# A change to a kernel

A Trainium2 kernel in raw Bass. Each change is traced through the code before it is run; then its result is given, and at the end why.

## The inputs

From the reference program:

~~~python
kernel_name = 'mk_prb_d2_jaxref_r8_0c3c84'
~~~

The reference program's inputs, by name, type and shape:

~~~text
L0_attn_x: float32 [8, 512, 128]
L0_attn_Q: float32 [64, 128, 16]
L0_attn_K: float32 [64, 128, 16]
L0_attn_V: float32 [64, 128, 16]
L0_attn_W: float32 [128, 64, 16]
L0_ffn_router_weight: float32 [32, 128]
L0_ffn_e_score_bias: float32 [32]
L0_ffn_gate_up_proj: float32 [32, 128, 128]
L0_ffn_down_proj: float32 [32, 128, 64]
L0_ffn_shared_gate_w: float32 [128, 128]
L0_ffn_shared_up_w: float32 [128, 128]
L0_ffn_shared_down_w: float32 [128, 128]
L1_attn_norm_w: float32 [128]
L1_attn_Wq: float32 [128, 128]
L1_attn_Wk: float32 [128, 64]
L1_attn_Wv: float32 [128, 64]
L1_attn_Wo: float32 [128, 128]
L1_attn_gate: float32 []
L1_attn_log_temperature: float32 []
L1_ffn_qweights: int32 [6, 128, 128]
L1_ffn_scales: float32 [6, 128, 8]
L1_ffn_biases: float32 [6, 128]
L1_ffn_lora_a: float32 [6, 32, 128]
L1_ffn_lora_b: float32 [6, 128, 32]
L1_ffn_ln_gamma: float32 [3, 128]
L1_ffn_ln_beta: float32 [3, 128]
~~~

## The kernel

This version passes the check below. Parts that the changes do not touch are left out, as marked.

~~~python
from contextlib import ExitStack
import concourse.bass as bass
from concourse import mybir
F32 = mybir.dt.float32
F32R = mybir.dt.float32r
BF16 = mybir.dt.bfloat16
I32 = mybir.dt.int32
U32 = mybir.dt.uint32
ACT = mybir.ActivationFunctionType
ALU = mybir.AluOpType
AX = mybir.AxisListType.X
P = 128
B, T, D = 8, 512, 128
TILES = T // P
H0, DQ = 16, 64
PAIRS = H0 // 2
E, I, TOPK = 32, 64, 6
UNITS = 1 + E // 2
H1, KV1, HD1 = 4, 2, 32
QKV1 = (H1 + 2 * KV1) * HD1
R, GROUP, NLIN = 32, 16, 6
BLOCKS = NLIN // 2
EPS = 1e-5
EPS_RMS = 1e-6
EPS_L2 = 1e-12
NORM_MIN = 1e-12
NEG = -1e30
GONE = -3e38
TAKEN = 3e38
SCALE0 = (DQ / D) / DQ
OUT0 = 1.0 / H0
G = 4
ROUNDS0 = B * PAIRS
TT = B * TILES
LNS = 1 + BLOCKS
STEPS = BLOCKS * G
CHUNKS = [[(0, 3, 0)], [(1, 3, 0)], [(0, 2, 0), (0, 0, 384)], [(1, 2, 0), (1, 0, 384)], [(0, 1, 0)], [(1, 1, 0)]]
NCH = len(CHUNKS)
SLOT = {3: 0, 2: 1, 0: 2, 1: 3}
PROB = {3: 0, 2: 512, 0: 896, 1: 1024}
HALF = 1280
def split_matmul(nc, out, lhs, rhs, start, stop, **kw):
    (lh, ll), (rh, rl) = lhs, rhs
    nc.tensor.matmul(out, lh, rh, start=start, stop=False, **kw)
    nc.tensor.matmul(out, lh, rl, start=False, stop=False, **kw)
    return nc.tensor.matmul(out, ll, rh, start=False, stop=stop, **kw)
class Chain:
    def __init__(self, eng, sem, base):
        self.eng, self.sem, self.base, self.n = eng, sem, base, 0
    def step(self, ins):
        ins.then_inc(self.sem, 1)
        self.n += 1
        self.eng.wait_ge(self.sem, self.base + self.n)
        return self
def build(nc, a, out_dram):
    with ExitStack() as ctx:
        def sb(name, shape, dt=F32):
            return ctx.enter_context(nc.sbuf_tensor(name, shape, dt))
        def sem(name):
            return ctx.enter_context(nc.semaphore(name))
        x_all = sb("x_all", [P, B, TILES, D])
        wraw = sb("wraw", [P, UNITS, 2 * P])
        wqkv_raw = wraw[:, 0:12, :].rearrange("p u n -> p (u n)")
        wqkv_hi = sb("wqkv_hi", [P, 3, PAIRS, P], F32R)
        wqkv_lo = sb("wqkv_lo", [P, 3, PAIRS, P], F32R)
        gu_hi = sb("gu_hi", [P, UNITS, 2 * P], F32R)
        gu_lo = sb("gu_lo", [P, UNITS, 2 * P], F32R)
# ... lines 68 to 70 left out
        ebias = sb("ebias", [P, E])
# ... lines 72 to 76 left out
        lin = sb("lin", [P, NLIN, D])
# ... lines 78 to 93 left out
        xn = sb("xn", [P, TILES, D])
        xt_hi = sb("xt_hi", [P, T], F32R)
        xt_lo = sb("xt_lo", [P, T], F32R)
        wst_hi = sb("wst_hi", [P, 2, P], F32R)
        wst_lo = sb("wst_lo", [P, 2, P], F32R)
        wv_hi = sb("wv_hi", [P, P], F32R)
        wv_lo = sb("wv_lo", [P, P], F32R)
        qk_hi = sb("qk_hi", [P, 2, T], F32R)
        qk_lo = sb("qk_lo", [P, 2, T], F32R)
        v0 = sb("v0", [P, TILES, P])
# ... lines 104 to 109 left out
        comb3 = sb("comb3", [P, TT, P], BF16)
# ... lines 111 to 113 left out
        rsmall = sb("rsmall", [P, 2, TT])
        top8 = sb("top8", [P, TT, 8])
# ... lines 116 to 118 left out
        flat_pt = pt[:, :, :, :, :].rearrange("p h j t q -> p (h j t q)")
        flat_yt = yt[:, :, :].rearrange("p n t -> p (n t)")
        qw = probs[:, 0:NLIN * D].rearrange("p (n d) -> p n d", n=NLIN).bitcast(I32)
        qs = probs[:, HALF:HALF + NLIN * D].rearrange("p (n d) -> p n d", n=NLIN)
        logits, rl, rexp, comb = (flat_yt[:, n * TT * E:(n + 1) * TT * E].rearrange("p (t e) -> p t e", e=E) for n in range(4))
        logits_b = logits.rearrange("p (b t) e -> p b t e", t=TILES)
        xn_setup = [flat_pt[:, s * T:(s + 1) * T].rearrange("p (t d) -> p t d", t=TILES) for s in range(2)]
        xt_setup = [flat_pt[:, (2 + s) * T:(3 + s) * T] for s in range(2)]
        corr = flat_pt[:, 4 * T:4 * T + TT * (E + 2)].rearrange("p (t e) -> p t e", e=E + 2)
        left = flat_pt[:, 0:TT * (E + 2)].rearrange("p (t e) -> p t e", e=E + 2)
        sg = probs[:, 0:2 * T].rearrange("p (s t) -> p s t", s=2)
        hm = probs[:, 2 * T:4 * T].rearrange("p (s t) -> p s t", s=2)
        room = [gu_hi[:, :, :].bitcast(F32).rearrange("p u n -> p (u n)"), gu_lo[:, :, :].bitcast(F32).rearrange("p u n -> p (u n)"),
                flat_yt, wraw[:, :, :].rearrange("p u n -> p (u n)")]
        def rows(v):
            return v.rearrange("p (t n) -> p t n", t=TILES)
# ... lines 135 to 141 left out
        QK = (H1 + KV1) * HD1
# ... lines 143 to 145 left out
        psum = ctx.enter_context(nc.psum_tensor("psum", [P, 8, 512], F32))
        bank = [psum[:, i, :] for i in range(8)]
        score_bank = bank[0:3]
        turn_bank = bank[3:5]
        Q0, Q1, Y = bank[5], bank[6], bank[7]
        ACC = Y
        UNIT_BANKS = [bank[0:3], [bank[3], bank[4], bank[6]]]
        x_loaded = sem("x_loaded")
        qkvw_loaded = sem("qkvw_loaded")
        guw_loaded = sem("guw_loaded")
        w_loaded = sem("w_loaded")
        const_ready = sem("const_ready")
        pool_setup = sem("pool_setup")
        hi_setup = sem("hi_setup")
        lo_setup = sem("lo_setup")
        xt_copied = sem("xt_copied")
        dve_setup = sem("dve_setup")
        act_setup = sem("act_setup")
        lora_done = sem("lora_done")
        dve_chain = sem("dve_chain")
        var_ready = sem("var_ready")
        rstd_ready = sem("rstd_ready")
        row_ready = sem("row_ready")
# ... lines 169 to 172 left out
        rl_ready = sem("rl_ready")
        rexp_done = sem("rexp_done")
        comb_ready = sem("comb_ready")
        combt_done = sem("combt_done")
        combt_ready = sem("combt_ready")
        wst_ready = sem("wst_ready")
        wv_ready = sem("wv_ready")
        qk_done = sem("qk_done")
        qk_hi_ready = sem("qk_hi_ready")
        qk_lo_ready = sem("qk_lo_ready")
        v_done = sem("v_done")
        v_ready = sem("v_ready")
        scored = sem("scored")
        max_ready = sem("max_ready")
        exp_done = sem("exp_done")
# ... lines 188 to 223 left out
        def wait_alone(eng, s, value):
            eng.wait_ge(s, value)
            eng.sem_inc(waits_over, 1)
        x_v = a["x"].rearrange("b (t p) d -> b p t d", p=P)
        out_v = out_dram.rearrange("b (t p) d -> b p t d", p=P)
        GROUPS = B // G
        X_LOADS = 16 * (B + 1)
# ... lines 231 to 254 left out
        W_LOADS = 16 * len(small_loads)
        @block.gpsimd
        def _(pool):
# ... lines 258 to 285 left out
            def stage_qk(n, p):
                pool.tensor_copy(wst_hi[:, :, :], wqkv_hi[:, 0:2, p, :]).then_inc(wst_ready, 1)
                pool.tensor_copy(wst_lo[:, :, :], wqkv_lo[:, 0:2, p, :]).then_inc(wst_ready, 1)
# ... lines 289 to 296 left out
            def stage_gu(n, u, s):
                pool.tensor_copy(gst_hi[:, s, :], gu_hi[:, u, :]).then_inc(gst_ready, 1)
                pool.tensor_copy(gst_lo[:, s, :], gu_lo[:, u, :]).then_inc(gst_ready, 1)
            def stage_first(b):
                stage_qk(b * PAIRS, 0)
                wait_alone(pool, qk_done, (b * PAIRS + 1) * 2)
                stage_qk(b * PAIRS + 1, 1)
            def first_layer(b):
                with pool.Fori(0, PAIRS - 2) as p:
                    divide_by_sums(b * PAIRS + p)
                    wait_alone(pool, qk_done, (b * PAIRS + p) * 2 + 4)
                    stage_qk(b * PAIRS + p + 2, p + 2)
                for s in range(2):
                    divide_by_sums(b * PAIRS + PAIRS - 2 + s)
                    stage_gu(b * UNITS + s, s, s)
                wait_alone(pool, gu_done, b * UNITS + 1)
                stage_gu(b * UNITS + 2, 2, 0)
                with pool.Fori(0, (UNITS - 3) // 2) as i:
                    for s in range(2):
                        wait_alone(pool, gu_done, b * UNITS + i * 2 + s + 2)
                        stage_gu(b * UNITS + i * 2 + s + 3, i * 2 + (s + 3), (s + 1) % 2)
            pool.wait_ge(lo_setup, 2)
            pool.wait_ge(hi_setup, 2)
            stage_first(0)
            with pool.Fori(0, B - 1) as b:
                first_layer(b)
                stage_first(b + 1)
# ... lines 324 to 326 left out
                def inv_sqrt(n, g):
                    pool.wait_ge(var_ready, q * LNS * G + n + 2)
                    s = slice(g * TILES, (g + 1) * TILES)
                    pool.tensor_tensor(rstd[:, s], var[:, s], mhalf[:, s], ALU.pow).then_inc(rstd_ready, 1)
# ... lines 331 to 348 left out
        def _(act):
# ... lines 350 to 353 left out
            with act.Fori(0, B // 2) as i:
                for s in range(2):
                    act.wait_ge(tr_done, i * 2 + s + 1)
                    act.activation(xt_setup[s], bank[s], ACT.Copy).then_inc(xt_copied, 1)
            act.wait_ge(guw_loaded, 16)
            act.activation(gu_hi[:, :, :], wraw[:, :, :], ACT.Copy).then_inc(hi_setup, 1)
            act.wait_ge(rl_ready, 1)
            act.activation(rexp, rl, ACT.Exp).then_inc(rexp_done, 1)
            act.wait_ge(w_loaded, W_LOADS)
            act.activation(w_out0[:, :, :], w_out0[:, :, :], ACT.Copy, scale=OUT0).then_inc(act_setup, 1)
            act.activation(wqkv1[:, :], wqkv1[:, :], ACT.Copy, scale=norm_w[:, 0:1]).then_inc(act_setup, 1)
            act.activation(wo1[:, :], wo1[:, :], ACT.Copy, scale=gate1[:, 0:1]).then_inc(act_setup, 1)
            act.activation(temp1[:, 1:2], temp1[:, 0:1], ACT.Exp).then_inc(act_setup, 1)
            def copy_xt(n):
                act.wait_ge(tr_done, n + (B + 1))
                act.activation(xt_hi[:, :], Q0, ACT.Copy).then_inc(xt_hi_ready, 1)
            def stage_v(p):
                act.activation(wv_hi[:, :], wqkv_hi[:, 2, p, :], ACT.Copy).then_inc(wv_ready, 1)
                act.activation(wv_lo[:, :], wqkv_lo[:, 2, p, :], ACT.Copy).then_inc(wv_ready, 1)
            def exps(rnd, middle=None):
                for c in range(NCH):
                    act.wait_ge(max_ready, rnd * NCH + c + 1)
                    for h, t, o in CHUNKS[c]:
                        w = P * (t + 1)
                        s = slice(SLOT[t], SLOT[t] + 1)
                        last = act.activation(probs[:, h * HALF + PROB[t]:h * HALF + PROB[t] + w], score_bank[c % 3][:, o:o + w],
                                              ACT.Exp, bias=mneg[:, h, s], accum_out=rsum[:, h, s])
                    last.then_inc(exp_done, 1)
                    if c == 2 and middle is not None:
                        middle()
            def values(n, p):
                copy_v(n)
                stage_v(p)
            def copy_v(n):
                act.wait_ge(v_done, n + 1)
                act.activation(v0[:, :, :].rearrange("p t n -> p (t n)"), Q0, ACT.Copy).then_inc(v_ready, 1)
            def split_qk(n, scale):
                act.wait_ge(qk_done, n * 2 + 1)
                act.activation(qk_hi[:, 0, :], Q0, ACT.Copy, scale=scale).then_inc(qk_hi_ready, 1)
                act.wait_ge(qk_done, n * 2 + 2)
                act.activation(qk_hi[:, 1, :], Q1, ACT.Copy).then_inc(qk_hi_ready, 1)
            def copy_y(n, dst):
                act.wait_ge(y_done, n + 1)
                act.activation(dst, Y, ACT.Copy).then_inc(y_ready, 1)
            def silu(n, s, wait_buffer):
                act.wait_ge(gu_done, n + 1)
                if wait_buffer:
                    act.wait_ge(hm_ready, n - 1)
                act.activation(sg[:, s, :], UNIT_BANKS[s][0], ACT.Silu).then_inc(silu_done, 1)
            def store_rows(n, src):
                act.activation(x_all[:, n, :, :].rearrange("p t d -> p (t d)"), src, ACT.Copy).then_inc(rows_ready, 1)
            def first_pair(b):
                copy_xt(b)
                split_qk(b * PAIRS, SCALE0)
                act.wait_ge(combt_done, b + 1)
                act.activation(combt[:, :], bank[4].bitcast(BF16)[:, 0:T], ACT.Copy).then_inc(combt_ready, 1)
                stage_v(0)
                exps(b * PAIRS)
                split_qk(b * PAIRS + 1, SCALE0)
            def first_layer(b):
                with act.Fori(0, PAIRS - 2) as p:
                    pair = b * PAIRS + p
                    exps(pair + 1, lambda: values(pair, p + 1))
                    split_qk(pair + 2, SCALE0)
                    copy_y(pair, yt[:, p, :])
                pair = b * PAIRS + PAIRS - 1
                exps(pair, lambda: values(pair - 1, PAIRS - 1))
                copy_y(pair - 1, yt[:, PAIRS - 2, :])
                copy_v(pair)
                act.wait_ge(turned, pair * NCH + NCH)
                silu(b * UNITS, 0, False)
                copy_y(pair, yt[:, PAIRS - 1, :])
                silu(b * UNITS + 1, 1, False)
                silu(b * UNITS + 2, 0, True)
                with act.Fori(0, (UNITS - 3) // 2) as i:
                    for s in range(2):
                        silu(b * UNITS + i * 2 + (s + 3), (s + 1) % 2, True)
            def take_rows(b):
                act.wait_ge(acc_done, b + 1)
                store_rows(b, ACC)
            first_pair(0)
            with act.Fori(0, B - 1) as b:
                first_layer(b)
                first_pair(b + 1)
                take_rows(b)
            first_layer(B - 1)
            take_rows(B - 1)
# ... lines 441 to 455 left out
                def take_ffn(g):
                    act.wait_ge(ffn_done, n0 + g + 1)
                    act.activation(xn1[g].rearrange("p t d -> p (t d)"), bank[g], ACT.Copy).then_inc(ffn_ready, 1)
# ... lines 459 to 464 left out
                def take_rows1(g):
                    act.wait_ge(rows_done, n0 + g + 1)
                    store_rows(n0 + g, Q0)
# ... lines 468 to 476 left out
        GROUP_LINKS = (2 * LNS + 4) * G
        @block.vector
        def _(dve):
# ... lines 480 to 488 left out
            def norm_rows(b, dst):
                for t in range(TILES):
                    last = dve.tensor_scalar(dst[:, t, :], x_all[:, b, t, :], mv_b[:, b, t, 0:1], rstd_b[:, b, t:t + 1],
                                             ALU.subtract, ALU.mult)
                last.then_inc(row_ready, 1)
            def take_logits(b, s):
                dve.wait_ge(logits_done, b + 1)
                dve.tensor_copy(logits_b[:, b, :, :], bank[2 + s][:, 0:TILES * E].rearrange("p (t e) -> p t e", e=E)).then_inc(dve_chain, 1)
            for s in range(2):
                dve.wait_ge(rstd_ready, s + 1)
                norm_rows(s, xn_setup[s])
            dve.wait_ge(hi_setup, 1)
            dve.tensor_tensor(wqkv_lo[:, :, :, :].rearrange("p a b n -> p (a b n)"), wqkv_raw,
                              wqkv_hi[:, :, :, :].rearrange("p a b n -> p (a b n)").bitcast(F32), ALU.subtract).then_inc(lo_setup, 1)
            dve.wait_ge(rstd_ready, B)
            with dve.Fori(0, B // 2 - 1) as i:
                for s in range(2):
                    take_logits(i * 2 + s, s)
                    norm_rows(i * 2 + (s + 2), xn_setup[s])
            for s in range(2):
                take_logits(B - 2 + s, s)
            chain.n += B
            dve.wait_ge(dve_chain, chain.n)
            def over_experts(v):
                return v.unsqueeze(2).to_broadcast([P, TT, E])
            sm, ri = rsmall[:, 0, :], rsmall[:, 1, :]
            chain.step(dve.tensor_reduce(sm, logits, AX, ALU.max, negate=True))
            dve.tensor_tensor(rl, logits, over_experts(sm), ALU.add).then_inc(rl_ready, 1)
            dve.wait_ge(hi_setup, 2)
            dve.tensor_tensor(gu_lo[:, :, :], wraw[:, :, :], gu_hi[:, :, :].bitcast(F32), ALU.subtract).then_inc(lo_setup, 1)
            dve.wait_ge(w_loaded, W_LOADS)
            dve.wait_ge(rexp_done, 1)
            chain.step(dve.tensor_reduce(sm, rexp, AX, ALU.add))
            chain.step(dve.reciprocal(ri, sm))
            chain.step(dve.tensor_tensor(rl, rexp, over_experts(ri), ALU.mult))
            chain.step(dve.tensor_tensor(corr[:, :, 0:E], rl, ebias[:, :].unsqueeze(1).to_broadcast([P, TT, E]), ALU.add))
            for t in range(TT):
                last = dve.max(top8[:, t, :], corr[:, t, 0:E])
            chain.step(last)
            chain.step(dve.memset(top8[:, :, TOPK:8], GONE))
            dve.wait_ge(const_ready, 1)
            for t in range(TT):
                last = dve.match_replace(left[:, t, :], top8[:, t, :], corr[:, t, :], TAKEN)
            chain.step(last)
            chain.step(dve.tensor_tensor(comb, left[:, :, 0:E], corr[:, :, 0:E], ALU.not_equal))
            chain.step(dve.tensor_tensor(comb, comb, rl, ALU.mult))
            chain.step(dve.tensor_reduce(sm, comb, AX, ALU.add))
            chain.step(dve.tensor_scalar(sm, sm, NORM_MIN, None, ALU.max))
            chain.step(dve.reciprocal(ri, sm))
            chain.step(dve.tensor_tensor(comb, comb, over_experts(ri), ALU.mult))
            chain.step(dve.tensor_copy(comb3[:, :, 0:E], comb))
            chain.step(dve.tensor_tensor(comb, comb, comb3[:, :, 0:E], ALU.subtract))
            chain.step(dve.tensor_copy(comb3[:, :, E:2 * E], comb))
            dve.tensor_tensor(comb3[:, :, 2 * E:3 * E], comb, comb3[:, :, E:2 * E], ALU.subtract).then_inc(comb_ready, 1)
            dve.tensor_copy(lin[:, :, :], qw).then_inc(dve_setup, 1)
            dve.wait_ge(dve_setup, 1)
            dve.tensor_scalar(lin[:, :, :], lin[:, :, :], 1.0 / 7.5, -1.0, ALU.mult, ALU.add).then_inc(dve_setup, 1)
            dve.wait_ge(dve_setup, 2)
            dve.tensor_tensor(lin[:, :, :], lin[:, :, :], qs, ALU.mult).then_inc(dve_setup, 1)
            dve.wait_ge(dve_setup, 3)
            dve.wait_ge(lora_done, 1)
            lin_v = lin[:, :, :].rearrange("p i o -> p (i o)")
            dve.tensor_tensor(lin_v[:, 0:512], lin_v[:, 0:512], bank[4], ALU.add).then_inc(dve_setup, 1)
            dve.tensor_tensor(lin_v[:, 512:768], lin_v[:, 512:768], bank[5][:, 0:256], ALU.add).then_inc(dve_setup, 1)
            def split_xt(b):
                dve.wait_ge(xt_hi_ready, b + 1)
                dve.tensor_tensor(xt_lo[:, :], Q0, xt_hi[:, :].bitcast(F32), ALU.subtract).then_inc(xt_lo_ready, 1)
            def split_qk(n, scale):
                dve.wait_ge(qk_hi_ready, n * 2 + 1)
                dve.scalar_tensor_tensor(qk_lo[:, 0, :], Q0, scale, qk_hi[:, 0, :].bitcast(F32),
                                         ALU.mult, ALU.subtract).then_inc(qk_lo_ready, 1)
                dve.wait_ge(qk_hi_ready, n * 2 + 2)
                dve.tensor_tensor(qk_lo[:, 1, :], Q1, qk_hi[:, 1, :].bitcast(F32), ALU.subtract).then_inc(qk_lo_ready, 1)
# ... lines 562 to 566 left out
            def row_maxima(rnd, c):
                dve.wait_ge(scored, rnd * NCH + c + 1)
                for h, t, o in CHUNKS[c]:
                    last = dve.tensor_reduce(mneg[:, h, SLOT[t]:SLOT[t] + 1], score_bank[c % 3][:, o:o + P * (t + 1)], AX, ALU.max, negate=True)
                last.then_inc(max_ready, 1)
            def invert_sums(rnd, c):
                dve.wait_ge(exp_done, rnd * NCH + c + 1)
                h, s = CHUNKS[c][0][0], SLOT[CHUNKS[c][0][1]]
                s = slice(s, s + len(CHUNKS[c]))
                dve.reciprocal(rinv[:, h, s], rsum[:, h, s]).then_inc(rinv_ready, 1)
            LAG = 2
            def attend(turn, score):
                for c in range(NCH):
                    if turn is not None:
                        take_turned(turn, c)
                    if score is not None:
                        row_maxima(score, c)
                        if c >= LAG:
                            invert_sums(score, c - LAG)
                if score is not None:
                    for c in range(NCH - LAG, NCH):
                        invert_sums(score, c)
            def hidden(n, s, wait_buffer):
                dve.wait_ge(silu_done, n + 1)
                dve.tensor_tensor(sg[:, s, :], sg[:, s, :], UNIT_BANKS[s][1], ALU.mult).then_inc(su_done, 1)
                dve.wait_ge(su_done, n + 1)
                if wait_buffer is not None:
                    dve.wait_ge(down_done, wait_buffer)
                dve.tensor_tensor(hm[:, s, :], sg[:, s, :], UNIT_BANKS[s][2], ALU.mult).then_inc(hm_ready, 1)
            def first_pair(b):
                split_xt(b)
                split_qk(b * PAIRS, SCALE0)
                attend(None, b * PAIRS)
                split_qk(b * PAIRS + 1, SCALE0)
            def first_layer(b, last=False):
                with dve.Fori(0, PAIRS - 2) as p:
                    pair = b * PAIRS + p
                    attend(pair, pair + 1)
                    split_qk(pair + 2, SCALE0)
                pair = b * PAIRS + PAIRS - 1
                attend(pair - 1, pair)
                attend(pair, None)
                for u in range(3):
                    hidden(b * UNITS + u, u % 2, b * UNITS + 1 if u == 2 else None)
                if not last:
                    wait_alone(dve, tr_done, b + (B + 1))
                    norm_rows(b + 1, xn)
                with dve.Fori(0, (UNITS - 3) // 2) as i:
                    for s in range(2):
                        hidden(b * UNITS + i * 2 + (s + 3), (s + 1) % 2, b * UNITS + i * 2 + (s + 2))
            norm_rows(0, xn)
            first_pair(0)
            with dve.Fori(0, B - 1) as b:
                first_layer(b)
                first_pair(b + 1)
# ... lines 622 to 663 left out
                def add_hidden(i):
                    k, g = i // G, i % G
                    dve.wait_ge(f_done, n0 * (BLOCKS - 1) + i + 1)
                    dve.scalar_tensor_tensor(ht[g], bank[g], bias_col[:, 2 * k + 1:2 * k + 2], ht[g], ALU.add, ALU.add).then_inc(h_ready, 1)
# ... lines 668 to 698 left out
        def _(pe):
            mm = nc.tensor.matmul
            K = dict(skip_group_check=True)
            def transpose_rows(dst, src):
                for t in range(TILES):
                    last = nc.tensor.transpose(dst[:, t * P:(t + 1) * P], src[:, t, :], ident[:, :])
                return last
            pe.wait_ge(const_ready, 1)
            def turn_rows(b, s):
                pe.wait_ge(row_ready, b + 1)
                transpose_rows(bank[s], xn_setup[s]).then_inc(tr_done, 1)
            def router_logits(b, s):
                pe.wait_ge(xt_copied, b + 1)
                for t in range(TILES):
                    last = mm(bank[2 + s][:, t * E:(t + 1) * E], xt_setup[s][:, t * P:(t + 1) * P], rw_raw[:, :], start=True, stop=True)
                last.then_inc(logits_done, 1)
# ... lines 715 to 721 left out
            router_logits(B - 1, 1)
            pe.wait_ge(w_loaded, W_LOADS)
            for i in range(NLIN):
                o = psum[:, 4:6, :].rearrange("p b n -> p (b n)")[:, i * D:(i + 1) * D]
                last = mm(o, la[:, i, :], lb[:, i, :], start=True, stop=True)
            last.then_inc(lora_done, 1)
            pe.wait_ge(act_setup, 4)
            pe.wait_ge(comb_ready, 1)
            pe.wait_ge(dve_setup, 5)
            pe.wait_ge(lo_setup, 2)
            def project_qk(n):
                pe.wait_ge(wst_ready, n * 2 + 2)
                for i, rb in enumerate((Q0, Q1)):
                    split_matmul(nc, rb, (wst_hi[:, i, :], wst_lo[:, i, :]), (xt_hi[:, :], xt_lo[:, :]), True, True).then_inc(qk_done, 1)
            def project_v(n):
                pe.wait_ge(wv_ready, n * 2 + 2)
                for t in range(TILES):
                    c = slice(t * P, (t + 1) * P)
                    last = split_matmul(nc, Q0[:, c], (xt_hi[:, c], xt_lo[:, c]), (wv_hi[:, :], wv_lo[:, :]), True, True)
                last.then_inc(v_done, 1)
            def score_chunk(rnd, c, head_rows, first_round):
                if c >= 3 or not first_round:
                    pe.wait_ge(exp_done, rnd * NCH + (c - 2))
                sc = score_bank[c % 3]
                for i, (h, t, o) in enumerate(CHUNKS[c]):
                    r = head_rows[h]
                    w = P * (t + 1)
                    qs_, ks = slice(t * P, (t + 1) * P), slice(0, w)
                    split_matmul(nc, sc[:, o:o + w], (qk_hi[r, 0, qs_], qk_lo[r, 0, qs_]), (qk_hi[r, 1, ks], qk_lo[r, 1, ks]), i == 0, False, **K)
                    last = mm(sc[:, o + w - P:o + w], identb[:, :], causal[:, :], start=False, stop=True, **K)
                last.then_inc(scored, 1)
            def turn_chunk(rnd, c):
                pe.wait_ge(normed, rnd * NCH + c + 1)
                if c >= 2:
                    pe.wait_ge(pt_ready, rnd * NCH + (c - 1))
                for h, t, o in CHUNKS[c]:
                    for j in range(t + 1):
                        s = h * HALF + PROB[t] + j * P
                        last = nc.tensor.transpose(turn_bank[c % 2][:, o + j * P:o + (j + 1) * P], probs[:, s:s + P], ident[:, :])
                last.then_inc(turned, 1)
            def attend(turn, score, head_rows, qk, first_round=False, middle=None, ahead=None):
                for c in range(NCH):
                    if turn is not None and not (c == 0 and ahead is not None):
                        turn_chunk(turn, c)
                    if score is not None:
                        if c == 0:
                            pe.wait_ge(qk_lo_ready, qk * 2 + 2)
                        score_chunk(score, c, head_rows, first_round)
                    if c == 0 and ahead is not None:
                        ahead()
                        turn_chunk(turn, c)
                    if c == 2 and middle is not None:
                        middle()
# ... lines 775 to 783 left out
            def weigh_pair(n):
                pe.wait_ge(v_ready, n + 1)
                weigh_values(n, lambda k, h: v0[:, k, h * DQ:(h + 1) * DQ], DQ, 0)
# ... lines 787 to 794 left out
            def unit_down(u, n, s):
                pe.wait_ge(hm_ready, n + 1)
                for t in range(TILES):
                    last = mm(ACC[:, t * P:(t + 1) * P], hm[:, s, t * P:(t + 1) * P], down[:, u, :], start=False, stop=False, **K)
                return last.then_inc(down_done, 1)
            def project_out(t):
                for p in range(PAIRS):
                    last = mm(ACC[:, t * P:(t + 1) * P], yt[:, p, t * P:(t + 1) * P], w_out0[:, p, :], start=False, stop=False, **K)
                return last
            def first_rows(b):
                pe.wait_ge(row_ready, b + (B + 1))
                transpose_rows(Q0, xn).then_inc(tr_done, 1)
            def first_projection(b):
                for t in range(TILES):
                    last = nc.tensor.transpose(bank[4].bitcast(BF16)[:, t * P:(t + 1) * P], comb3_b[:, b, t, :], identb[:, :])
                last.then_inc(combt_done, 1)
                pe.wait_ge(xt_lo_ready, b + 1)
                project_qk(b * PAIRS)
            def first_scores(b, chunks):
                for c in chunks:
                    if c == 0:
                        pe.wait_ge(qk_lo_ready, b * PAIRS * 2 + 2)
                    score_chunk(b * PAIRS, c, ROWS0, True)
            def first_layer(b):
                with pe.Fori(0, PAIRS - 2) as p:
                    pair = b * PAIRS + p
                    attend(pair, pair + 1, ROWS0, pair + 1, middle=lambda: project_v(pair))
                    wait_alone(pe, v_ready, pair + 1)
                    project_qk(pair + 2)
                    weigh_pair(pair)
                pair = b * PAIRS + PAIRS - 1
                attend(pair - 1, pair, ROWS0, pair, middle=lambda: project_v(pair - 1))
                weigh_pair(pair - 1)
                project_v(pair)
                for c in range(3):
                    turn_chunk(pair, c)
                wait_alone(pe, exp_done, pair * NCH + NCH)
                wait_alone(pe, combt_ready, b + 1)
                project_unit(0, b * UNITS, 0, False)
                for c in range(3, NCH):
                    turn_chunk(pair, c)
                weigh_pair(pair)
                project_unit(1, b * UNITS + 1, 1, False)
                pe.wait_ge(y_ready, pair + 1)
                mm(ACC, ident[:, :], x_all[:, b, :, :].rearrange("p t d -> p (t d)"), start=True, stop=False, **K)
                unit_down(0, b * UNITS, 0)
                project_unit(2, b * UNITS + 2, 0, True)
                unit_down(1, b * UNITS + 1, 1)
                with pe.Fori(0, (UNITS - 3) // 2) as i:
                    for s in range(2):
                        n = b * UNITS + i * 2 + (s + 3)
                        project_unit(i * 2 + (s + 3), n, (s + 1) % 2, True)
                        unit_down(i * 2 + (s + 2), n - 1, s % 2)
            def last_unit(b):
                unit_down(UNITS - 1, b * UNITS + UNITS - 1, (UNITS - 1) % 2)
            first_rows(0)
            first_projection(0)
            first_scores(0, range(NCH))
            project_qk(1)
            with pe.Fori(0, B - 1) as b:
                first_layer(b)
                first_rows(b + 1)
                project_out(0)
                last_unit(b)
                first_projection(b + 1)
                project_out(1)
                first_scores(b + 1, range(3))
                project_out(2)
                first_scores(b + 1, range(3, NCH))
                project_qk((b + 1) * PAIRS + 1)
                project_out(3).then_inc(acc_done, 1)
            first_layer(B - 1)
            last_unit(B - 1)
            for t in range(TILES):
                last = project_out(t)
            last.then_inc(acc_done, 1)
            with pe.Fori(0, GROUPS) as q:
                n0 = q * G
                for g in range(G):
                    pe.wait_ge(row_ready, n0 + 2 * B + g + 1)
# ... lines 875 to 949 left out
def kernel(**inputs):
# ... lines 951 to 955 left out
    def heads_first(w):
        return w.transpose(1, 2, 0).reshape(D, H0 * DQ)
# ... lines 958 to 986 left out
    for name, v in lay.items():
        v = _np.ascontiguousarray(v)
        arrays[f"in_{name}"] = v
        args[name] = nc.dram_tensor(f"in_{name}", v.shape, _mybir.dt.from_np(v.dtype), kind="ExternalInput").ap()
    out = nc.dram_tensor("out_rows", (B, T, D), F32, kind="ExternalOutput").ap()
# ... lines 992 to 995 left out
~~~

## The check

Each version is built for the chip and then run in the instruction-level simulator with its race detector on. The run must end, and the outputs must be finite and agree with the reference within bounds. A version can fail by a data race, a semaphore race, a deadlock, NaN or inf, wrong values, a read of memory that it has not written, or a refusal by the build. The simulator fills memory that was never written with NaN and refuses most reads of bytes that still belong to an earlier tile.

## Change 1, to the kernel above

~~~diff
--- before.py
+++ after.py
@@ -36,6 +36,8 @@
 STEPS = BLOCKS * G
 CHUNKS = [[(0, 3, 0)], [(1, 3, 0)], [(0, 2, 0), (0, 0, 384)], [(1, 2, 0), (1, 0, 384)], [(0, 1, 0)], [(1, 1, 0)]]
 NCH = len(CHUNKS)
+VHALVES = H0 * DQ // 512
+FILLS = TILES * VHALVES
 SLOT = {3: 0, 2: 1, 0: 2, 1: 3}
 PROB = {3: 0, 2: 512, 0: 896, 1: 1024}
 HALF = 1280
@@ -96,8 +98,6 @@
         xt_lo = sb("xt_lo", [P, T], F32R)
         wst_hi = sb("wst_hi", [P, 2, P], F32R)
         wst_lo = sb("wst_lo", [P, 2, P], F32R)
-        wv_hi = sb("wv_hi", [P, P], F32R)
-        wv_lo = sb("wv_lo", [P, P], F32R)
         qk_hi = sb("qk_hi", [P, 2, T], F32R)
         qk_lo = sb("qk_lo", [P, 2, T], F32R)
         v0 = sb("v0", [P, TILES, P])
@@ -126,6 +126,9 @@
         xt_setup = [flat_pt[:, (2 + s) * T:(3 + s) * T] for s in range(2)]
         corr = flat_pt[:, 4 * T:4 * T + TT * (E + 2)].rearrange("p (t e) -> p t e", e=E + 2)
         left = flat_pt[:, 0:TT * (E + 2)].rearrange("p (t e) -> p t e", e=E + 2)
+        lora = flat_pt[:, 4 * T + TT * (E + 2):4 * T + TT * (E + 2) + NLIN * D]
+        v_all = wraw[:, :, :].rearrange("p u n -> p (u n)")[:, 0:TILES * H0 * DQ].rearrange("p (t n) -> p t n", t=TILES)
+        v_pairs = v_all.rearrange("p t (n m) -> p t n m", m=P)
         sg = probs[:, 0:2 * T].rearrange("p (s t) -> p s t", s=2)
         hm = probs[:, 2 * T:4 * T].rearrange("p (s t) -> p s t", s=2)
         room = [gu_hi[:, :, :].bitcast(F32).rearrange("p u n -> p (u n)"), gu_lo[:, :, :].bitcast(F32).rearrange("p u n -> p (u n)"),
@@ -159,9 +162,10 @@
         hi_setup = sem("hi_setup")
         lo_setup = sem("lo_setup")
         xt_copied = sem("xt_copied")
-        dve_setup = sem("dve_setup")
         act_setup = sem("act_setup")
         lora_done = sem("lora_done")
+        lora_taken = sem("lora_taken")
+        lin_ready = sem("lin_ready")
         dve_chain = sem("dve_chain")
         var_ready = sem("var_ready")
         rstd_ready = sem("rstd_ready")
@@ -176,11 +180,11 @@
         combt_done = sem("combt_done")
         combt_ready = sem("combt_ready")
         wst_ready = sem("wst_ready")
-        wv_ready = sem("wv_ready")
         qk_done = sem("qk_done")
         qk_hi_ready = sem("qk_hi_ready")
         qk_lo_ready = sem("qk_lo_ready")
         v_done = sem("v_done")
+        v_taken = sem("v_taken")
         v_ready = sem("v_ready")
         scored = sem("scored")
         max_ready = sem("max_ready")
@@ -315,9 +319,20 @@
                     for s in range(2):
                         wait_alone(pool, gu_done, b * UNITS + i * 2 + s + 2)
                         stage_gu(b * UNITS + i * 2 + s + 3, i * 2 + (s + 3), (s + 1) % 2)
+            pool.wait_ge(lo_setup, 1)
+            stage_qk(0, 0)
+            pool.wait_ge(w_loaded, W_LOADS)
+            setup.step(pool.tensor_copy(lin[:, :, :], qw))
+            setup.step(pool.tensor_scalar(lin[:, :, :], lin[:, :, :], 1.0 / 7.5, -1.0, ALU.mult, ALU.add))
+            setup.step(pool.tensor_tensor(lin[:, :, :], lin[:, :, :], qs, ALU.mult))
+            pool.wait_ge(hi_setup, 2)
+            pool.tensor_tensor(gu_lo[:, :, :], wraw[:, :, :], gu_hi[:, :, :].bitcast(F32), ALU.subtract).then_inc(lo_setup, 1)
+            pool.wait_ge(lora_taken, 2)
+            pool.tensor_tensor(lin[:, :, :].rearrange("p i o -> p (i o)"), lin[:, :, :].rearrange("p i o -> p (i o)"), lora,
+                               ALU.add).then_inc(lin_ready, 1)
+            pool.wait_ge(qk_done, 2)
+            stage_qk(1, 1)
             pool.wait_ge(lo_setup, 2)
-            pool.wait_ge(hi_setup, 2)
-            stage_first(0)
             with pool.Fori(0, B - 1) as b:
                 first_layer(b)
                 stage_first(b + 1)
@@ -355,21 +370,19 @@
                 for s in range(2):
                     act.wait_ge(tr_done, i * 2 + s + 1)
                     act.activation(xt_setup[s], bank[s], ACT.Copy).then_inc(xt_copied, 1)
-            act.wait_ge(guw_loaded, 16)
-            act.activation(gu_hi[:, :, :], wraw[:, :, :], ACT.Copy).then_inc(hi_setup, 1)
-            act.wait_ge(rl_ready, 1)
-            act.activation(rexp, rl, ACT.Exp).then_inc(rexp_done, 1)
             act.wait_ge(w_loaded, W_LOADS)
             act.activation(w_out0[:, :, :], w_out0[:, :, :], ACT.Copy, scale=OUT0).then_inc(act_setup, 1)
             act.activation(wqkv1[:, :], wqkv1[:, :], ACT.Copy, scale=norm_w[:, 0:1]).then_inc(act_setup, 1)
             act.activation(wo1[:, :], wo1[:, :], ACT.Copy, scale=gate1[:, 0:1]).then_inc(act_setup, 1)
             act.activation(temp1[:, 1:2], temp1[:, 0:1], ACT.Exp).then_inc(act_setup, 1)
+            act.wait_ge(lora_done, 1)
+            act.activation(lora[:, 0:512], bank[6], ACT.Copy).then_inc(lora_taken, 1)
+            act.activation(lora[:, 512:NLIN * D], bank[7][:, 0:NLIN * D - 512], ACT.Copy).then_inc(lora_taken, 1)
+            act.wait_ge(guw_loaded, 16)
+            act.activation(gu_hi[:, :, :], wraw[:, :, :], ACT.Copy).then_inc(hi_setup, 1)
             def copy_xt(n):
                 act.wait_ge(tr_done, n + (B + 1))
                 act.activation(xt_hi[:, :], Q0, ACT.Copy).then_inc(xt_hi_ready, 1)
-            def stage_v(p):
-                act.activation(wv_hi[:, :], wqkv_hi[:, 2, p, :], ACT.Copy).then_inc(wv_ready, 1)
-                act.activation(wv_lo[:, :], wqkv_lo[:, 2, p, :], ACT.Copy).then_inc(wv_ready, 1)
             def exps(rnd, middle=None):
                 for c in range(NCH):
                     act.wait_ge(max_ready, rnd * NCH + c + 1)
@@ -381,12 +394,13 @@
                     last.then_inc(exp_done, 1)
                     if c == 2 and middle is not None:
                         middle()
-            def values(n, p):
-                copy_v(n)
-                stage_v(p)
-            def copy_v(n):
-                act.wait_ge(v_done, n + 1)
-                act.activation(v0[:, :, :].rearrange("p t n -> p (t n)"), Q0, ACT.Copy).then_inc(v_ready, 1)
+            def take_values(b):
+                for f in range(FILLS):
+                    t, half = f // VHALVES, f % VHALVES
+                    act.wait_ge(v_done, b * FILLS + f + 1)
+                    act.activation(v_all[:, t, half * 512:(half + 1) * 512], bank[3 + f % 2], ACT.Copy).then_inc(v_taken, 1)
+            def stage_v(n, p):
+                act.activation(v0[:, :, :], v_pairs[:, :, p, :], ACT.Copy).then_inc(v_ready, 1)
             def split_qk(n, scale):
                 act.wait_ge(qk_done, n * 2 + 1)
                 act.activation(qk_hi[:, 0, :], Q0, ACT.Copy, scale=scale).then_inc(qk_hi_ready, 1)
@@ -402,24 +416,26 @@
                 act.activation(sg[:, s, :], UNIT_BANKS[s][0], ACT.Silu).then_inc(silu_done, 1)
             def store_rows(n, src):
                 act.activation(x_all[:, n, :, :].rearrange("p t d -> p (t d)"), src, ACT.Copy).then_inc(rows_ready, 1)
-            def first_pair(b):
-                copy_xt(b)
-                split_qk(b * PAIRS, SCALE0)
+            def copy_combt(b):
                 act.wait_ge(combt_done, b + 1)
                 act.activation(combt[:, :], bank[4].bitcast(BF16)[:, 0:T], ACT.Copy).then_inc(combt_ready, 1)
-                stage_v(0)
+            def first_pair(b):
+                take_values(b)
+                act.wait_ge(v_taken, b * FILLS + FILLS)
+                stage_v(b * PAIRS, 0)
                 exps(b * PAIRS)
                 split_qk(b * PAIRS + 1, SCALE0)
             def first_layer(b):
                 with act.Fori(0, PAIRS - 2) as p:
                     pair = b * PAIRS + p
-                    exps(pair + 1, lambda: values(pair, p + 1))
+                    exps(pair + 1)
                     split_qk(pair + 2, SCALE0)
                     copy_y(pair, yt[:, p, :])
+                    stage_v(pair + 1, p + 1)
                 pair = b * PAIRS + PAIRS - 1
-                exps(pair, lambda: values(pair - 1, PAIRS - 1))
+                exps(pair)
                 copy_y(pair - 1, yt[:, PAIRS - 2, :])
-                copy_v(pair)
+                stage_v(pair, PAIRS - 1)
                 act.wait_ge(turned, pair * NCH + NCH)
                 silu(b * UNITS, 0, False)
                 copy_y(pair, yt[:, PAIRS - 1, :])
@@ -431,9 +447,19 @@
             def take_rows(b):
                 act.wait_ge(acc_done, b + 1)
                 store_rows(b, ACC)
+            copy_xt(0)
+            act.wait_ge(rl_ready, 1)
+            act.activation(rexp, rl, ACT.Exp).then_inc(rexp_done, 1)
+            split_qk(0, SCALE0)
+            act.wait_ge(lo_setup, 2)
+            act.wait_ge(lin_ready, 1)
             first_pair(0)
+            copy_combt(0)
             with act.Fori(0, B - 1) as b:
                 first_layer(b)
+                copy_xt(b + 1)
+                split_qk((b + 1) * PAIRS, SCALE0)
+                copy_combt(b + 1)
                 first_pair(b + 1)
                 take_rows(b)
             first_layer(B - 1)
@@ -494,62 +520,6 @@
             def take_logits(b, s):
                 dve.wait_ge(logits_done, b + 1)
                 dve.tensor_copy(logits_b[:, b, :, :], bank[2 + s][:, 0:TILES * E].rearrange("p (t e) -> p t e", e=E)).then_inc(dve_chain, 1)
-            for s in range(2):
-                dve.wait_ge(rstd_ready, s + 1)
-                norm_rows(s, xn_setup[s])
-            dve.wait_ge(hi_setup, 1)
-            dve.tensor_tensor(wqkv_lo[:, :, :, :].rearrange("p a b n -> p (a b n)"), wqkv_raw,
-                              wqkv_hi[:, :, :, :].rearrange("p a b n -> p (a b n)").bitcast(F32), ALU.subtract).then_inc(lo_setup, 1)
-            dve.wait_ge(rstd_ready, B)
-            with dve.Fori(0, B // 2 - 1) as i:
-                for s in range(2):
-                    take_logits(i * 2 + s, s)
-                    norm_rows(i * 2 + (s + 2), xn_setup[s])
-            for s in range(2):
-                take_logits(B - 2 + s, s)
-            chain.n += B
-            dve.wait_ge(dve_chain, chain.n)
-            def over_experts(v):
-                return v.unsqueeze(2).to_broadcast([P, TT, E])
-            sm, ri = rsmall[:, 0, :], rsmall[:, 1, :]
-            chain.step(dve.tensor_reduce(sm, logits, AX, ALU.max, negate=True))
-            dve.tensor_tensor(rl, logits, over_experts(sm), ALU.add).then_inc(rl_ready, 1)
-            dve.wait_ge(hi_setup, 2)
-            dve.tensor_tensor(gu_lo[:, :, :], wraw[:, :, :], gu_hi[:, :, :].bitcast(F32), ALU.subtract).then_inc(lo_setup, 1)
-            dve.wait_ge(w_loaded, W_LOADS)
-            dve.wait_ge(rexp_done, 1)
-            chain.step(dve.tensor_reduce(sm, rexp, AX, ALU.add))
-            chain.step(dve.reciprocal(ri, sm))
-            chain.step(dve.tensor_tensor(rl, rexp, over_experts(ri), ALU.mult))
-            chain.step(dve.tensor_tensor(corr[:, :, 0:E], rl, ebias[:, :].unsqueeze(1).to_broadcast([P, TT, E]), ALU.add))
-            for t in range(TT):
-                last = dve.max(top8[:, t, :], corr[:, t, 0:E])
-            chain.step(last)
-            chain.step(dve.memset(top8[:, :, TOPK:8], GONE))
-            dve.wait_ge(const_ready, 1)
-            for t in range(TT):
-                last = dve.match_replace(left[:, t, :], top8[:, t, :], corr[:, t, :], TAKEN)
-            chain.step(last)
-            chain.step(dve.tensor_tensor(comb, left[:, :, 0:E], corr[:, :, 0:E], ALU.not_equal))
-            chain.step(dve.tensor_tensor(comb, comb, rl, ALU.mult))
-            chain.step(dve.tensor_reduce(sm, comb, AX, ALU.add))
-            chain.step(dve.tensor_scalar(sm, sm, NORM_MIN, None, ALU.max))
-            chain.step(dve.reciprocal(ri, sm))
-            chain.step(dve.tensor_tensor(comb, comb, over_experts(ri), ALU.mult))
-            chain.step(dve.tensor_copy(comb3[:, :, 0:E], comb))
-            chain.step(dve.tensor_tensor(comb, comb, comb3[:, :, 0:E], ALU.subtract))
-            chain.step(dve.tensor_copy(comb3[:, :, E:2 * E], comb))
-            dve.tensor_tensor(comb3[:, :, 2 * E:3 * E], comb, comb3[:, :, E:2 * E], ALU.subtract).then_inc(comb_ready, 1)
-            dve.tensor_copy(lin[:, :, :], qw).then_inc(dve_setup, 1)
-            dve.wait_ge(dve_setup, 1)
-            dve.tensor_scalar(lin[:, :, :], lin[:, :, :], 1.0 / 7.5, -1.0, ALU.mult, ALU.add).then_inc(dve_setup, 1)
-            dve.wait_ge(dve_setup, 2)
-            dve.tensor_tensor(lin[:, :, :], lin[:, :, :], qs, ALU.mult).then_inc(dve_setup, 1)
-            dve.wait_ge(dve_setup, 3)
-            dve.wait_ge(lora_done, 1)
-            lin_v = lin[:, :, :].rearrange("p i o -> p (i o)")
-            dve.tensor_tensor(lin_v[:, 0:512], lin_v[:, 0:512], bank[4], ALU.add).then_inc(dve_setup, 1)
-            dve.tensor_tensor(lin_v[:, 512:768], lin_v[:, 512:768], bank[5][:, 0:256], ALU.add).then_inc(dve_setup, 1)
             def split_xt(b):
                 dve.wait_ge(xt_hi_ready, b + 1)
                 dve.tensor_tensor(xt_lo[:, :], Q0, xt_hi[:, :].bitcast(F32), ALU.subtract).then_inc(xt_lo_ready, 1)
@@ -574,6 +544,61 @@
                 h, s = CHUNKS[c][0][0], SLOT[CHUNKS[c][0][1]]
                 s = slice(s, s + len(CHUNKS[c]))
                 dve.reciprocal(rinv[:, h, s], rsum[:, h, s]).then_inc(rinv_ready, 1)
+            for s in range(2):
+                dve.wait_ge(rstd_ready, s + 1)
+                norm_rows(s, xn_setup[s])
+            dve.wait_ge(hi_setup, 1)
+            dve.tensor_tensor(wqkv_lo[:, :, :, :].rearrange("p a b n -> p (a b n)"), wqkv_raw,
+                              wqkv_hi[:, :, :, :].rearrange("p a b n -> p (a b n)").bitcast(F32), ALU.subtract).then_inc(lo_setup, 1)
+            dve.wait_ge(rstd_ready, B)
+            with dve.Fori(0, B // 2 - 1) as i:
+                for s in range(2):
+                    take_logits(i * 2 + s, s)
+                    norm_rows(i * 2 + (s + 2), xn_setup[s])
+            for s in range(2):
+                take_logits(B - 2 + s, s)
+            chain.n += B
+            dve.wait_ge(dve_chain, chain.n)
+            norm_rows(0, xn)
+            def over_experts(v):
+                return v.unsqueeze(2).to_broadcast([P, TT, E])
+            sm, ri = rsmall[:, 0, :], rsmall[:, 1, :]
+            chain.step(dve.tensor_reduce(sm, logits, AX, ALU.max, negate=True))
+            dve.tensor_tensor(rl, logits, over_experts(sm), ALU.add).then_inc(rl_ready, 1)
+            split_xt(0)
+            dve.wait_ge(rexp_done, 1)
+            chain.step(dve.tensor_reduce(sm, rexp, AX, ALU.add))
+            chain.step(dve.reciprocal(ri, sm))
+            split_qk(0, SCALE0)
+            chain.step(dve.tensor_tensor(rl, rexp, over_experts(ri), ALU.mult))
+            dve.wait_ge(w_loaded, W_LOADS)
+            chain.step(dve.tensor_tensor(corr[:, :, 0:E], rl, ebias[:, :].unsqueeze(1).to_broadcast([P, TT, E]), ALU.add))
+            for t in range(TT):
+                last = dve.max(top8[:, t, :], corr[:, t, 0:E])
+            chain.step(last)
+            for c in range(3):
+                row_maxima(0, c)
+            chain.step(dve.memset(top8[:, :, TOPK:8], GONE))
+            dve.wait_ge(const_ready, 1)
+            for t in range(TT):
+                last = dve.match_replace(left[:, t, :], top8[:, t, :], corr[:, t, :], TAKEN)
+            chain.step(last)
+            for c in range(3):
+                row_maxima(0, c + 3)
+                invert_sums(0, c)
+            chain.step(dve.tensor_tensor(comb, left[:, :, 0:E], corr[:, :, 0:E], ALU.not_equal))
+            chain.step(dve.tensor_tensor(comb, comb, rl, ALU.mult))
+            chain.step(dve.tensor_reduce(sm, comb, AX, ALU.add))
+            chain.step(dve.tensor_scalar(sm, sm, NORM_MIN, None, ALU.max))
+            chain.step(dve.reciprocal(ri, sm))
+            chain.step(dve.tensor_tensor(comb, comb, over_experts(ri), ALU.mult))
+            for c in range(3, NCH):
+                invert_sums(0, c)
+            split_qk(1, SCALE0)
+            chain.step(dve.tensor_copy(comb3[:, :, 0:E], comb))
+            chain.step(dve.tensor_tensor(comb, comb, comb3[:, :, 0:E], ALU.subtract))
+            chain.step(dve.tensor_copy(comb3[:, :, E:2 * E], comb))
+            dve.tensor_tensor(comb3[:, :, 2 * E:3 * E], comb, comb3[:, :, E:2 * E], ALU.subtract).then_inc(comb_ready, 1)
             LAG = 2
             def attend(turn, score):
                 for c in range(NCH):
@@ -614,8 +639,6 @@
                 with dve.Fori(0, (UNITS - 3) // 2) as i:
                     for s in range(2):
                         hidden(b * UNITS + i * 2 + (s + 3), (s + 1) % 2, b * UNITS + i * 2 + (s + 2))
-            norm_rows(0, xn)
-            first_pair(0)
             with dve.Fori(0, B - 1) as b:
                 first_layer(b)
                 first_pair(b + 1)
@@ -722,23 +745,24 @@
             router_logits(B - 1, 1)
             pe.wait_ge(w_loaded, W_LOADS)
             for i in range(NLIN):
-                o = psum[:, 4:6, :].rearrange("p b n -> p (b n)")[:, i * D:(i + 1) * D]
+                o = psum[:, 6:8, :].rearrange("p b n -> p (b n)")[:, i * D:(i + 1) * D]
                 last = mm(o, la[:, i, :], lb[:, i, :], start=True, stop=True)
             last.then_inc(lora_done, 1)
-            pe.wait_ge(act_setup, 4)
-            pe.wait_ge(comb_ready, 1)
-            pe.wait_ge(dve_setup, 5)
-            pe.wait_ge(lo_setup, 2)
+            pe.wait_ge(lora_taken, 2)
             def project_qk(n):
                 pe.wait_ge(wst_ready, n * 2 + 2)
                 for i, rb in enumerate((Q0, Q1)):
                     split_matmul(nc, rb, (wst_hi[:, i, :], wst_lo[:, i, :]), (xt_hi[:, :], xt_lo[:, :]), True, True).then_inc(qk_done, 1)
-            def project_v(n):
-                pe.wait_ge(wv_ready, n * 2 + 2)
-                for t in range(TILES):
-                    c = slice(t * P, (t + 1) * P)
-                    last = split_matmul(nc, Q0[:, c], (xt_hi[:, c], xt_lo[:, c]), (wv_hi[:, :], wv_lo[:, :]), True, True)
-                last.then_inc(v_done, 1)
+            def project_values(b):
+                for f in range(FILLS):
+                    t, half = f // VHALVES, f % VHALVES
+                    if f >= 2:
+                        pe.wait_ge(v_taken, b * FILLS + f - 1)
+                    elif f == 1 and not isinstance(b, int):
+                        pe.wait_ge(combt_ready, b + 1)
+                    c, n = slice(t * P, (t + 1) * P), PAIRS // VHALVES
+                    w = [v[:, 2, half * n:(half + 1) * n, :].rearrange("p n m -> p (n m)") for v in (wqkv_hi, wqkv_lo)]
+                    split_matmul(nc, bank[3 + f % 2], (xt_hi[:, c], xt_lo[:, c]), w, True, True).then_inc(v_done, 1)
             def score_chunk(rnd, c, head_rows, first_round):
                 if c >= 3 or not first_round:
                     pe.wait_ge(exp_done, rnd * NCH + (c - 2))
@@ -804,12 +828,14 @@
             def first_rows(b):
                 pe.wait_ge(row_ready, b + (B + 1))
                 transpose_rows(Q0, xn).then_inc(tr_done, 1)
-            def first_projection(b):
+            def turn_weights(b):
                 for t in range(TILES):
                     last = nc.tensor.transpose(bank[4].bitcast(BF16)[:, t * P:(t + 1) * P], comb3_b[:, b, t, :], identb[:, :])
                 last.then_inc(combt_done, 1)
+            def first_projections(b):
                 pe.wait_ge(xt_lo_ready, b + 1)
                 project_qk(b * PAIRS)
+                project_values(b)
             def first_scores(b, chunks):
                 for c in chunks:
                     if c == 0:
@@ -818,14 +844,12 @@
             def first_layer(b):
                 with pe.Fori(0, PAIRS - 2) as p:
                     pair = b * PAIRS + p
-                    attend(pair, pair + 1, ROWS0, pair + 1, middle=lambda: project_v(pair))
-                    wait_alone(pe, v_ready, pair + 1)
+                    attend(pair, pair + 1, ROWS0, pair + 1)
                     project_qk(pair + 2)
                     weigh_pair(pair)
                 pair = b * PAIRS + PAIRS - 1
-                attend(pair - 1, pair, ROWS0, pair, middle=lambda: project_v(pair - 1))
+                attend(pair - 1, pair, ROWS0, pair)
                 weigh_pair(pair - 1)
-                project_v(pair)
                 for c in range(3):
                     turn_chunk(pair, c)
                 wait_alone(pe, exp_done, pair * NCH + NCH)
@@ -847,27 +871,35 @@
                         unit_down(i * 2 + (s + 2), n - 1, s % 2)
             def last_unit(b):
                 unit_down(UNITS - 1, b * UNITS + UNITS - 1, (UNITS - 1) % 2)
+            pe.wait_ge(lo_setup, 1)
             first_rows(0)
-            first_projection(0)
+            first_projections(0)
             first_scores(0, range(NCH))
             project_qk(1)
+            pe.wait_ge(comb_ready, 1)
+            pe.wait_ge(v_taken, FILLS)
+            turn_weights(0)
+            pe.wait_ge(act_setup, 4)
+            pe.wait_ge(combt_ready, 1)
             with pe.Fori(0, B - 1) as b:
                 first_layer(b)
                 first_rows(b + 1)
                 project_out(0)
                 last_unit(b)
-                first_projection(b + 1)
+                turn_weights(b + 1)
+                first_projections(b + 1)
+                first_scores(b + 1, range(3))
                 project_out(1)
-                first_scores(b + 1, range(3))
-                project_out(2)
                 first_scores(b + 1, range(3, NCH))
                 project_qk((b + 1) * PAIRS + 1)
+                project_out(2)
                 project_out(3).then_inc(acc_done, 1)
             first_layer(B - 1)
             last_unit(B - 1)
             for t in range(TILES):
                 last = project_out(t)
             last.then_inc(acc_done, 1)
+            pe.wait_ge(lin_ready, 1)
             with pe.Fori(0, GROUPS) as q:
                 n0 = q * G
                 for g in range(G):
~~~

### Trace

1. The diff, hunk by hunk.
 - Constants: VHALVES = 16*64/512 = 2, FILLS = 8.
 - `wv_hi`, `wv_lo` removed.
 - New views: `lora` in pt, `v_all`/`v_pairs` in wraw.
 - Semaphores: `dve_setup`, `wv_ready` out; `lora_taken`, `lin_ready`, `v_taken` in.
 - Pool: staged start, `lin` dequantisation, `gu_lo`, the LoRA add.
 - ACT setup: reordered; takes LoRA from banks 6 and 7; `stage_v` on wv removed.
 - ACT: `take_values` (banks 3, 4), new `stage_v` into v0, split `first_pair`, new prologue.
 - DVE: setup block moved below the helpers and interleaved with round 0; `lin` work removed.
 - PE: LoRA in banks 6:8; `project_values` replaces `project_v`; waits removed or moved; `project_out` reordered.

2. Views. pt's dims h, j, t, q give 2*4*4*128 = 4096 columns if every axis is full; the declaration is left out. `corr` spans 2048 to 2048+32*34 = 3136, `lora` spans 3136 to 3904, and `xn_setup`/`xt_setup` lie in 0 to 2048. No overlap. `v_all` needs 4*1024 = 4096 columns of wraw's 17*256 = 4352. Space shrinks by the wv buffers.

3. Does `v_all` overwrite weights still being read? wraw is read by the wqkv split, by ACT's `gu_hi`, and by Pool's `gu_lo`. ACT runs `act.wait_ge(lo_setup, 2)` before `first_pair(0)`. The two increments are DVE's `wqkv_lo` and Pool's `gu_lo`, so both readers are done; `gu_hi` precedes `gu_lo` through `hi_setup`. Closed.

4. `lo_setup` now has increments from two engines. Can Pool's increment satisfy a wait for 1 meant for DVE's? Pool itself executes `pool.wait_ge(lo_setup, 1)` before issuing `gu_lo`, so DVE's always comes first. PE's and Pool's waits for 1 are therefore unambiguous. `wqkv_hi` is covered because DVE waited for `hi_setup` 1 before subtracting.

5. Pool prologue. `qw` and `qs` live in probs and arrive with `w_loaded`, which is waited for. The three `lin` steps go through `setup.step`, each waiting for the previous one; `setup` is not in the printed lines, though `pool_setup` exists. The add waits for `lora_taken` 2, both copies into `lora`. Pool reads SBUF only, as the Trainium skill's GPSIMD page requires. ACT's exps write probs only after `act.wait_ge(lin_ready, 1)`, so qw/qs and `lora` are consumed first.

6. Start-up cycle check.
 - ACT: `act_setup`, `lora_done`, the copies, `guw_loaded`, `gu_hi`, `copy_xt(0)` at `tr_done` 9, rexp, `split_qk(0)`.
 - PE: LoRA, `lora_taken` 2, `lo_setup` 1, `first_rows(0)` at `row_ready` 9. DVE supplies that ninth increment by `norm_rows(0, xn)` before the router softmax.
 - DVE issues `rl` before `split_xt(0)`, so ACT's `rl_ready` wait after `copy_xt(0)` is met. DVE's `rexp_done` wait follows `xt_lo_ready`; PE can then project, ACT can split, and DVE's `split_qk(0)` proceeds.
 - ACT's `lin_ready` depends only on Pool and earlier ACT work. No cycle.

7. Round 0 on DVE. Chunks 0 to 2 are scored without `exp_done`; maxima 1 to 3 release ACT. `row_maxima(0, 3)` needs `scored` 4, hence `exp_done` 1, hence `max_ready` 1, already issued. At the end, maxima 4 to 6 and inverses 1 to 6 are all produced. `split_qk(1)` needs PE's `project_qk(1)`, which needs `wst_ready` 4; Pool stages it after `qk_done` 2. PE waits for `comb_ready` only after `project_qk(1)`, so this does not block. The `chain.step` list has the same members, leaving `chain.n` unchanged for the later base.

8. PSUM before the loop. LoRA moves to Q1 and Y; PE waits for `lora_taken` 2 before writing either. Bank 3 held odd router logits; `xt_lo_ready` 1 follows DVE's wait on `dve_chain`, so their reads are finished before `project_values(0)`.

9. `project_values`, b = 0: f=0 goes to bank 3, f=1 to bank 4; f=2 waits for `v_taken` 1, f=4 for 3, f=7 for 6. Each value is exactly the drain of f-2 from that bank. For b=3: f=2 waits for 25 after 24 earlier drains, and f=7 for 30. ACT waits for `v_done` 8b+f+1. The split matmul writes 512 fp32 columns, one bank; pairs 0..3 or 4..7 land in the matching half of `v_all`.

10. Does f=1 overwrite the transposed weights in bank 4? For b+1 the value is an expression, so PE waits for `combt_ready` (b+1)+1. ACT issues `copy_combt(b+1)` before `first_pair(b+1)`, and it needs nothing from `project_values`. For b=0 the order is reversed: `turn_weights(0)` waits for `v_taken` 8. f=0 in later layers reuses bank 3 after `last_unit`, whose `hm_ready` for unit 16 follows unit 15's reads of banks 3, 4 and 6.

11. Does `turn_chunk(first pair, 0)` overwrite bank 3 before ACT drains it? It waits for `normed`, which follows the exponentials. ACT waited for `v_taken` 8b+8 before those. PE also waits for `combt_ready` 1 before the first loop, covering bank 4.

12. v0 traffic. `first_pair` stages index 0, loop trips p=0, 3, 5 stage 1, 4, 6, and the tail stages 7: eight `v_ready` per row, matching `weigh_pair`'s n+1. Each `stage_v(pair + 1, ...)` follows `copy_y(pair)`, whose `y_done` says that v0 has been read. The v0 fill for the next row follows the last `copy_y`. RAW on `v_all` is held by `act.wait_ge(v_taken, b * FILLS + FILLS)`.

13. Removed `wait_alone(pe, v_ready, pair + 1)`: it protected Q0 between `project_v` and `project_qk`. Q0 now carries only q, and `attend` waits for `qk_lo_ready` (pair+1)*2+2 before `project_qk(pair + 2)`. Its other effect needs care: `v_ready` of the first pair now precedes `take_rows(b)`. Can `weigh_pair` overwrite ACC in bank 7 before ACT stores the row? In the preceding `attend`, chunk 3 of round pair+1 waits for `exp_done` (pair+1)*6+1. ACT issues that exponential after `take_rows(b)`, and the Trainium skill's tensor page gives ScalarE a strict FIFO. The store is therefore ordered ahead of the weighing.

14. Reordered `project_out`. All four add into ACC with start=False, and `acc_done` follows the last. Reads of `yt` stay before the next row's `copy_y`, since ACT's `take_rows` waits for `acc_done`. Scores, value and q/k projections touch banks 0 to 6, not 7.

15. Remaining handoffs. comb and rexp occupy `yt`; PE waits for `comb_ready` before any `weigh_pair`, so `copy_y(0)` follows. `act_setup` 4 precedes `project_out`; `lin_ready` precedes the second stage. Pool has both `hi_setup` 2 and `lo_setup` 2 before `stage_gu`. Second-stage use of wraw is left out, but the last `stage_v` precedes the final units through `v_ready`.

16. Weighing: no fault follows from the printed lines. The riskiest new access is the reuse of banks 3 and 4, closed by `v_taken` and `combt_ready`; the early `v_ready` against ACC is closed by chunk 3's `exp_done` wait. The residual risk lies in the left-out lines that use `setup` and wraw. The forecast is a pass.

Verdict before the run: it passes the check (chance of passing: 82 in 100).

### Result

The version passed the check.

## Why change 1 passed

A near version failed with a data race:

~~~text
RaceCondition: Single-core race (core 0)
READ(wraw) without proper synchronization with prior op WRITE(wraw) which is Activation instruction #50, but this READ is only synchronized with Activation instructions through #49.
Prior Instruction I-944 : ACT Activation wait:S[v_done]>=7 out=[dt.float32@wraw_set+3072:[[4352, 128], [1, 512]]] in=[dt.float32@psum_set+1536:[[4096, 128], [1, 512]], 0, 1, 0] func=ActivationFunctionType.Copy  update:S[v_taken]++1
Current Instruction I-947 : ACT Activation out=[dt.float32@v0_set:[[512, 128], [1, 512]]] in=[dt.float32@wraw_set:[[4352, 128], [1024, 4], [1, 128]], 0, 1, 0] func=ActivationFunctionType.Copy  update:S[v_ready]++1
~~~

From that version to this one:

~~~diff
--- before.py
+++ after.py
@@ -322,10 +322,10 @@
             pool.wait_ge(lo_setup, 1)
             stage_qk(0, 0)
-            pool.wait_ge(hi_setup, 2)
-            pool.tensor_tensor(gu_lo[:, :, :], wraw[:, :, :], gu_hi[:, :, :].bitcast(F32), ALU.subtract).then_inc(lo_setup, 1)
             pool.wait_ge(w_loaded, W_LOADS)
             setup.step(pool.tensor_copy(lin[:, :, :], qw))
             setup.step(pool.tensor_scalar(lin[:, :, :], lin[:, :, :], 1.0 / 7.5, -1.0, ALU.mult, ALU.add))
             setup.step(pool.tensor_tensor(lin[:, :, :], lin[:, :, :], qs, ALU.mult))
+            pool.wait_ge(hi_setup, 2)
+            pool.tensor_tensor(gu_lo[:, :, :], wraw[:, :, :], gu_hi[:, :, :].bitcast(F32), ALU.subtract).then_inc(lo_setup, 1)
             pool.wait_ge(lora_taken, 2)
             pool.tensor_tensor(lin[:, :, :].rearrange("p i o -> p (i o)"), lin[:, :, :].rearrange("p i o -> p (i o)"), lora,
@@ -422,4 +422,5 @@
             def first_pair(b):
                 take_values(b)
+                act.wait_ge(v_taken, b * FILLS + FILLS)
                 stage_v(b * PAIRS, 0)
                 exps(b * PAIRS)
@@ -452,4 +453,5 @@
             split_qk(0, SCALE0)
             act.wait_ge(lo_setup, 2)
+            act.wait_ge(lin_ready, 1)
             first_pair(0)
             copy_combt(0)
@@ -879,4 +881,5 @@
             turn_weights(0)
             pe.wait_ge(act_setup, 4)
+            pe.wait_ge(combt_ready, 1)
             with pe.Fori(0, B - 1) as b:
                 first_layer(b)
~~~

The easiest place to break is ACT reading its own recent writes. `take_values` drains eight fills into `v_all`; `stage_v(b * PAIRS, 0)` then reads columns 0 to 127 of each 1024-column row block. The last fill it needs is f=6, written at `wraw` offset 3072. The line `act.wait_ge(v_taken, b * FILLS + FILLS)` orders that read after all eight drains, f=7 included, which later pairs need.

The near version lacked that line. Its message names I-944, the f=6 drain waiting for `v_done` 7, against the `v0` copy I-947, synchronised only through Activation #49. The code gives that limit: before f=7 PE waits for `v_taken` 6, which covers drains f=0 to 5, and ACT's last wait is for `v_done` 8. No wait ahead of the copy covered the seventh drain, #50.

The deciding rule stands behind the message: even on one engine, a read needs a wait or an explicit drain that covers the write. The Trainium skill's evidence is narrower: its VectorE page measures stale same-engine reads, including a ScalarE accumulator output used as the next `scale`. Here the f=7 drain lies between the pair; harm on a chip is not run.

The trace in hindsight. The forecast was right. Step 12 decided it: "RAW on `v_all` is held by" the `v_taken` wait, the line whose absence failed the near version. No step's conclusion is false, but two sentences say too much. Step 6 has `lin_ready` depend "only on Pool and earlier ACT work", yet Pool first passes `pool.wait_ge(lo_setup, 1)`, which DVE's `wqkv_lo` subtraction satisfies, and ACT's LoRA copies wait for PE's `lora_done`; both come early, so there is still no cycle. Step 13's "Q0 now carries only q" holds inside the pair loop only, since `first_rows` also writes Q0. Recounted: for b=3, f=2 waits for 25 and f=7 for 30. Step 16 ranked bank reuse above this access, though the near run failed here. Step 5 rested on the unprinted `setup`, step 15 on unprinted second-stage use of `wraw`; the pass settles both for the simulator only.

To carry over. When a change makes one engine read a buffer that the same engine has just filled, count which drain its last wait actually covers: a bank-reuse handshake with another engine can stop short of the newest write, as it did here at six of eight.
